# A change to a kernel

A Trainium2 kernel in Tile. Each change is traced through the code before it is run; then its result is given, and at the end why.

## The kernel

This version passes the check below. Parts that the changes do not touch are left out, as marked.

~~~python
import math
from contextlib import ExitStack
import numpy as np
import concourse.bass as bass
import concourse.tile as tile
from concourse import mybir
from concourse._compat import with_exitstack
F32 = mybir.dt.float32
F16 = mybir.dt.float16
BF16 = mybir.dt.bfloat16
I32 = mybir.dt.int32
AF = mybir.ActivationFunctionType
# ... lines 13 to 15 left out
P = 128
C = 128
V = 3 * C
R_CUT = 1.4415
N_RBF = 20
EPS = 1e-05
MAGIC = 12582912.0
TWO_PI = float(np.nextafter(np.float32(2.0 * math.pi), np.float32(0.0)))
NORM = 0.5 * math.sqrt(2.0 / R_CUT)
FEAT = 32
CHUNK = 512
WIN = 32
TPC = CHUNK // P
CPG = P // WIN
# ... lines 30 to 37 stand in the diff
LAG = 2
def by_component(ap):
    return ap.rearrange("p (k c) -> p k c", k=3)
class Shared:
    pass
@with_exitstack
def gnn_resnorm(
# ... lines 45 to 64 left out
):
    nc = tc.nc
    n_nodes, width = x.shape
    n_edges = src.shape[0]
    NB = -(-n_nodes // P)
    tail = n_nodes - (NB - 1) * P
    NCH = -(-n_edges // CHUNK)
    NGR = -(-NCH // CPG)
    NCP = NGR * CPG
    sh = Shared()
    sh.x, sh.src, sh.dst, sh.edge_attr, sh.edge_weight, sh.out = (
        x, src, dst, edge_attr, edge_weight, out,
    )
    sh.n_nodes, sh.width, sh.n_edges, sh.NB, sh.tail = n_nodes, width, n_edges, NB, tail
    sh.NCH, sh.NGR, sh.NCP = NCH, NGR, NCP
    const = ctx.enter_context(tc.tile_pool(name="const", bufs=1))
    fields = ctx.enter_context(tc.tile_pool(name="fields", bufs=1))
    front_scope = ctx.enter_context(ExitStack())
    front = front_scope.enter_context(tc.tile_pool(name="front", bufs=1))
# ... lines 84 to 97 left out
    dst_r = edge_rows(dst, 1, I32, 0, "dst_r")
    src_r = edge_rows(src, 1, I32, 0, "src_r")
    wgt_r = edge_rows(edge_weight, 1, F32, 1.0, "wgt_r")
    att_r = edge_rows(edge_attr, 3, F32, 0.0, "att_r")
    sh.store = const.tile([P, NB * width * 3 // 2], F32, name="store")
    sh.xt = sh.store[:, : NB * width].rearrange("p (b f) -> p b f", f=width)
# ... lines 104 to 110 left out
    def load(ap, shape, name):
        t = const.tile(shape, F32, name=name)
        nc.sync.dma_start(t, ap)
        return t
    room = sh.store[:, NB * width :]
    sh.w1_sb, sh.w3_sb, sh.b3_sb = room[:C, :C], room[:C, C : C + V], room[0:1, C + V : C + 2 * V]
    nc.sync.dma_start(sh.w1_sb, w1)
    sh.b1_sb = load(b1.rearrange("(p o) -> p o", o=1), [C, 1], "b1_sb")
    nc.sync.dma_start(sh.w3_sb, w3)
    nc.sync.dma_start(sh.b3_sb, b3.rearrange("(o f) -> o f", o=1))
    w2_sb = const.tile([P, V], F32)
    for i in range(GROUP):
        nc.sync.dma_start(w2_sb[i * FEAT : i * FEAT + N_RBF, :], w2)
        nc.sync.dma_start(
            w2_sb[i * FEAT + N_RBF : i * FEAT + N_RBF + 1, :], b2.rearrange("(o f) -> o f", o=1)
        )
    sh.w2_sb = w2_sb
    sh.u_sb = load(u, [C, C], "u_sb")
    sh.v_sb = load(v, [C, C], "v_sb")
    sh.wu1_sb = load(wu1.rearrange("(h p) f -> p h f", p=C), [C, 2, C], "wu1_sb")
    sh.bu1_sb = load(bu1.rearrange("(p o) -> p o", o=1), [C, 1], "bu1_sb")
    sh.wu2_sb = const.tile([C, 2, C], F32, name="wu2_sb")
    sh.bu2_sb = const.tile([P, 2, C], F32, name="bu2_sb")
    for h, first in ((0, 0), (1, 2 * C)):
        nc.sync.dma_start(sh.wu2_sb[:, h, :], wu2[:, first : first + C])
        part_of = bass.AP(
# ... lines 137 to 143 stand in the diff
    def numbers(shape, pattern, base, step, name):
        t = const.tile(shape, F32, name=name)
        nc.gpsimd.iota(
            t, pattern=pattern, base=base, channel_multiplier=step,
            allow_small_or_imprecise_dtypes=True,
        )
        return t
    lane = numbers([P, P], [[1, P]], 0, 0, "lane")
# ... lines 152 to 158 stand in the diff
    nc.vector.tensor_copy(dst_f, dst_r)
    base = front.tile([NCP, 1], F32)
    nc.vector.tensor_copy(base, dst_f[:, 0:1])
    local_r = front.tile([NCP, CHUNK], F32)
# ... lines 163 to 177 stand in the diff
    nc.gpsimd.iota(
        real, pattern=[[1, CHUNK]], base=0, channel_multiplier=CHUNK,
        allow_small_or_imprecise_dtypes=True,
    )
    nc.vector.scalar_tensor_tensor(off, real, float(n_edges), off, op0=ALU.is_lt, op1=ALU.mult)
    misses = front.tile([NCP, 1], F32)
    nc.vector.tensor_reduce(misses, off, AX.X, ALU.max)
    ones = const.tile([P, P], F32)
# ... lines 186 to 191 stand in the diff
    sh.src_f = fields.tile([P, NGR, TPC * CPG], F32, name="src_f")
    sh.node = fields.tile([P, NGR], F32, name="node")
    src_f = front.tile([NCP, CHUNK], F32)
    nc.vector.tensor_copy(src_f, src_r)
    missed_i = fields.tile([1, 1], I32)
    with tc.tile_pool(name="ps_front", bufs=3, space=PSUM) as ps_front:
        missed = ps_front.tile([1, 1], F32, bufs=1)
        nc.tensor.matmul(missed, misses, ones[:NCP, 0:1], start=True, stop=True)
        nc.vector.tensor_copy(missed_i, missed)
        def by_tile(t, col, per, to):
            tp = ps_front.tile([P, TPC, P], F32, name="tp")
            view = t.rearrange("c (i e k) -> c i e k", i=TPC, k=per)
            for i in range(TPC):
                nc.tensor.transpose(tp[:, i, :NCP], view[:, i, :, col], ident[:NCP, :NCP])
            nc.scalar.copy(
                to.rearrange("p g (i j) -> p i g j", i=TPC),
                tp[:, :, :NCP].rearrange("p i (g j) -> p i g j", j=CPG),
            )
        by_tile(src_f, 0, 1, sh.src_f)
        nc.vector.tensor_copy(sh.src_i, sh.src_f)
        by_tile(local_r, 0, 1, sh.local)
# ... lines 213 to 218 stand in the diff
            part_i[:, 1:2], part_i[:, 0:1], CPG - 1, None, op0=ALU.bitwise_and
        )
        nc.vector.tensor_scalar(
            part_i[:, 2:3], part_i[:, 0:1], WIN - 1, None, op0=ALU.bitwise_and
        )
        part_f = front.tile([P, 2], F32)
        nc.vector.tensor_copy(part_f, part_i[:, 1:3])
        group_of = front.tile([P, 1], F32)
        nc.vector.tensor_sub(group_of, part, part_f[:, 0:1])
        quarter = numbers([P, P], [[1, CPG], [0, WIN]], 0, 0, "quarter")
        spread = front.tile([NCP, P], F32)
        nc.vector.tensor_scalar(
            spread, quarter[:NCP, :], part_f[:NCP, 0:1], None, op0=ALU.is_equal
        )
        first_chunk = numbers([P, NGR], [[CPG, NGR]], 0, 0, "first_chunk")
        bases = front.tile([NCP, NGR], F32)
        nc.vector.tensor_scalar(
            bases, first_chunk[:NCP, :], group_of[:NCP, :], base, op0=ALU.is_equal, op1=ALU.mult
        )
        node_p = ps_front.tile([P, NGR], F32, bufs=1)
        nc.tensor.matmul(node_p, spread, bases, start=True, stop=True)
        nc.vector.tensor_scalar(sh.node, node_p, part_f[:, 1:2], None, op0=ALU.add)
    sh.table1 = tc.dram_tile([NB * P, V + 2 * C], F32, name="table1")
    sh.table2 = tc.dram_tile([NB * P, width], F32, name="table2")
# ... lines 243 to 248 left out
def turns(nc, rbf, r, half_n, n):
    ratio = rbf.tile([P, n], F32, name="ratio")
    nc.vector.tensor_scalar(ratio, r, 1.0 / R_CUT, 1.0, op0=ALU.mult, op1=ALU.min)
    turn = rbf.tile([P, n, N_RBF + 1], F32, name="turn")
    nc.vector.tensor_mul(
        turn[:, :, :N_RBF],
        ratio[:, :, None].to_broadcast([P, n, N_RBF]),
        half_n[:, None, :].to_broadcast([P, n, N_RBF]),
    )
    nc.vector.tensor_scalar(turn[:, :, N_RBF], ratio, 0.5, 0.25, op0=ALU.mult, op1=ALU.add)
    whole = rbf.tile([P, n, N_RBF + 1], F32, name="whole")
    nc.vector.tensor_scalar(whole, turn, MAGIC, MAGIC, op0=ALU.add, op1=ALU.subtract)
    nc.vector.tensor_sub(turn, turn, whole)
# ... lines 262 to 264 left out
    nc.scalar.activation(wave, turn, AF.Sin, scale=TWO_PI)
# ... lines 266 to 278 left out
def second_table(tc, sh):
    nc = tc.nc
    NB, width, x1, ident = sh.NB, sh.width, sh.x1, sh.ident
    with tc.tile_pool(name="upd1", bufs=1) as one, tc.tile_pool(
        name="upd2", bufs=2
    ) as two, tc.tile_pool(name="ps_upd", bufs=1, space=PSUM) as ps_upd:
# ... lines 285 to 288 left out
        for b in range(NB):
            tp = ps_upd.tile([P, 4, P], F32, name="tp", bufs=2)
# ... lines 291 to 318 left out
            np_ = ps_upd.tile([P, P], F32, name="tp", bufs=2)
# ... lines 320 to 348 left out
def normalize(tc, sh, pool, b, row, y):
# ... lines 350 to 354 left out
    scale = pool.tile([P, 1], F32, name="scale")
# ... lines 356 to 363 left out
def first_table(tc, sh):
    nc = tc.nc
    NB = sh.NB
    with tc.tile_pool(name="node1", bufs=1) as one, tc.tile_pool(
        name="node2", bufs=2
    ) as two, tc.tile_pool(name="ps_node", bufs=2, space=PSUM) as ps_node:
        s_t = one.tile([C, NB * P], F32)
        h_t = one.tile([C, NB * P], F32)
        for b0 in range(0, NB, 4):
            n = min(4, NB - b0)
            cols = slice(b0 * P, (b0 + n) * P)
            tp = ps_node.tile([P, 4 * P], F32)
            for b in range(n):
                nc.tensor.transpose(tp[:, b * P : (b + 1) * P], sh.xt[:, b0 + b, V:], sh.ident)
            nc.vector.tensor_copy(s_t[:, cols], tp[:, : n * P])
# ... lines 379 to 389 left out
def table_row(nc, sh, pp, b, row):
    nc.scalar.copy(row[:, V:], pp[:, C:])
    nc.vector.tensor_mul(
        row[:, :V].rearrange("p (k c) -> p k c", k=3),
        sh.xt[:, b, :V].rearrange("p (c k) -> p k c", k=3),
        pp[:, None, :C].to_broadcast([P, 3, C]),
    )
    nc.sync.dma_start(sh.table1[b * P : (b + 1) * P, :], row)
def windowed(tc, sh):
    nc = tc.nc
    NB, NGR, NCH, width = sh.NB, sh.NGR, sh.NCH, sh.width
    lane, ident = sh.lane, sh.ident
    last_rows = sh.n_edges - (NCH - 1) * CHUNK
# ... lines 403 to 409 stand in the diff
            return 0
        n = CHUNK if c < NCH - 1 else last_rows
        return max(0, min(P, n - i * P))
    batches = [(g, i) for g in range(NGR) for i in range(TPC) if lanes(g, i, 0)]
    NT = len(batches)
    def tiles(g, i):
        return [j for j in range(CPG) if lanes(g, i, j)]
    def runs(g, i):
        out = []
        for j in tiles(g, i):
            if out and lanes(g, i, out[-1][-1]) == lanes(g, i, j):
                out[-1].append(j)
            else:
                out.append([j])
        return [(slice(js[0], js[-1] + 1), len(js), lanes(g, i, js[0])) for js in out]
    def own(b):
        return [g for g in (2 * b, 2 * b + 1) if g < NGR]
    def last_source(b):
        return min(2 * b + 2, NGR - 1)
    def group_rows(g):
        return max(j + 1 for j in range(CPG) if lanes(g, 0, j)) * WIN
    def last_tile(g, j):
        return max(i for i in range(TPC) if lanes(g, i, j))
# ... lines 433 to 439 stand in the diff
        at = NB * width + b * width // 2
        return sh.store[:, at : at + width // 2].bitcast(BF16)
    with tc.tile_pool(name="msg", bufs=4) as pool, tc.tile_pool(
        name="rbf", bufs=1
    ) as rbf, tc.tile_pool(name="ps_work", bufs=1, space=PSUM) as ps_work, tc.tile_pool(
        name="ps_sum", bufs=1, space=PSUM
    ) as ps_sum, tc.manual_schedule():
        number = pool.tile([P, LOW], F16, name="number", bufs=1)
        nc.gpsimd.iota(
# ... lines 449 to 456 stand in the diff
        ratio = every
        quarter = pool.tile([P, 1], F32, name="quarter", bufs=1)
# ... lines 459 to 466 stand in the diff
            nc.vector.scalar_tensor_tensor(inv, every, R_CUT, inv, op0=ALU.is_lt, op1=ALU.mult)
            nc.vector.tensor_scalar(ratio, every, 1.0 / R_CUT, 1.0, op0=ALU.mult, op1=ALU.min)
            nc.vector.memset(quarter, 0.25 * TWO_PI)
            nc.scalar.activation(fade, ratio, AF.Sin, bias=quarter, scale=-0.5 * TWO_PI)
        def fades():
            nc.vector.tensor_scalar(fade, fade, NORM, NORM, op0=ALU.mult, op1=ALU.add)
# ... lines 473 to 511 stand in the diff
                if b > 0:
                    put(slice(P - WIN, P), 2, 2 * b - 1)
                if 2 * b + 2 < NGR:
                    put(slice(0, WIN), 2, 2 * b + 2)
# ... lines 516 to 525 stand in the diff
                    out=rows_t[:n, j, :],
                    out_offset=None,
                    in_=sh.table1,
                    in_offset=bass.IndirectOffsetOnAxis(
                        ap=sh.src_i[:n, g, i * CPG + j : i * CPG + j + 1], axis=0
# ... lines 531 to 550 stand in the diff
            nc.scalar.activation(args, args, AF.Sin, scale=TWO_PI)
        basis = pool.tile([P, EPG, FEAT], F32, name="basis", bufs=1)
        nc.gpsimd.memset(basis[:, :, N_RBF:], 0.0)
        nc.gpsimd.memset(basis[:, :, N_RBF], 1.0)
# ... lines 555 to 561 stand in the diff
            tp = work()
            for i in range(TPC):
                nc.tensor.transpose(
                    tp[:, i * P : (i + 1) * P],
                    basis[:, i * CPG : (i + 1) * CPG, :].rearrange("p t f -> p (t f)"), ident,
                )
            turned[g] = pool.tile([P, TPC, P], F32, name="basis_t", bufs=2)
            nc.scalar.copy(turned[g].rearrange("p i e -> p (i e)"), tp)
        def make_hot(g):
            hot = pool.tile([P, EPG, WIN], F32, name="hot", bufs=2)
            nc.vector.tensor_tensor(
                hot,
                lane[:, None, :WIN].to_broadcast([P, EPG, WIN]),
                sh.local[:, g, :, None].to_broadcast([P, EPG, WIN]),
# ... lines 576 to 578 left out
        def make_spread(g, half):
            if half == 0:
                spread[g] = pool.tile([P, EPG, 3, WIN], F32, name="spread", bufs=2)
            n = EPG // 2
            at = slice(half * n, (half + 1) * n)
            nc.vector.tensor_mul(
                spread[g][:, at],
                hots[g][:, at, None, :].to_broadcast([P, n, 3, WIN]),
                sh.attr[:, g, at, :, None].to_broadcast([P, n, 3, WIN]),
# ... lines 588 to 598 stand in the diff
            nc.scalar.activation(quarter, quarter, AF.Relu, scale=-1.0, bias=1.0)
        def edge_factors(t):
            g, i = batches[t]
            eb = ps_work.tile([P, CPG, BANK], F32, name="eb")
            for j in tiles(g, i):
                rows = slice(j * FEAT, j * FEAT + N_RBF + 1)
                nc.tensor.matmul(
                    eb[:, j, :V], turned[g][rows, i, :], sh.w2_sb[rows, :],
                    start=True, stop=True,
                )
            ebs[t] = eb
        def messages(t):
            g, i = batches[t]
            eb, rows_t = ebs.pop(t), rows_of.pop(t)
            msg = pool.tile([P, CPG, V + 2 * C], F32, name="msg", bufs=2)
            for js, n, m in runs(g, i):
                nc.vector.tensor_mul(msg[:m, js, V:], rows_t[:m, js, V:], eb[:m, js, C:V])
                nc.vector.tensor_mul(
                    msg[:m, js, :V].rearrange("p t (k c) -> p t k c", k=3),
                    rows_t[:m, js, :V].rearrange("p t (k c) -> p t k c", k=3),
                    eb[:m, js, None, :C].to_broadcast([m, n, 3, C]),
                )
            msgs[t] = msg
        def mark_sources(t):
            g, i = batches[t]
            one = pool.tile([P, CPG, LOW], F16, name="one", bufs=2)
            for js, n, m in runs(g, i):
                e = g * EPG + i * CPG + js.start
                shape = [m, n, LOW // 2, 2]
                nc.vector.tensor_tensor(
                    one[:m, js, :].rearrange("p t (l h) -> p t l h", h=2),
                    number[:m, :].rearrange("p (l h) -> p l h", h=2)[:, None].to_broadcast(shape),
                    low[:m, e : e + n, None, :].to_broadcast(shape),
                    op=ALU.is_equal,
                )
            onehots[t] = one
        def add_messages(t):
            g, i = batches[t]
            if i == 0:
                aggs[g] = ps_sum.tile([P, width], F32, name="agg")
            agg, msg, js = aggs[g], msgs.pop(t), tiles(g, i)
            for j in js:
                m = lanes(g, i, j)
                nc.tensor.matmul(
                    agg[j * WIN : (j + 1) * WIN, :], hots[g][:m, i * CPG + j, :],
                    msg[:m, j, :width], start=(i == 0), stop=False, skip_group_check=True,
                )
            for c in range(3):
                for j in js:
                    m = lanes(g, i, j)
                    nc.tensor.matmul(
                        agg[j * WIN : (j + 1) * WIN, c * C : (c + 1) * C],
                        spread[g][:m, i * CPG + j, c, :], msg[:m, j, width:],
                        start=False, stop=(i == last_tile(g, j) and c == 2),
                        skip_group_check=True,
                    )
# ... lines 655 to 723 stand in the diff
        def take_block(b):
            blk, xb = blks.pop(b), sh.xt[:, b, :]
            x1 = pool.tile([P, width], F32, name="x1", bufs=2)
            nc.vector.tensor_add(
                x1[:, :V].rearrange("p (c k) -> p k c", k=3),
                xb[:, :V].rearrange("p (c k) -> p k c", k=3),
                by_component(blk[:, :V]),
            )
            nc.vector.tensor_add(x1[:, V:], xb[:, V:], blk[:, V:])
# ... lines 733 to 756 stand in the diff
            for i in range(4):
                nc.tensor.transpose(
                    tp[:, i * P : (i + 1) * P], x1s[b][:, i * C : (i + 1) * C], ident
                )
            x_t = pool.tile([P, 4, P], F32, name="x_t", bufs=1)
            nc.scalar.copy(x_t.rearrange("p i n -> p (i n)"), tp)
            upd[b] = [x_t]
        def times_u(b):
            (x_t,) = upd[b]
            vu_p = work()
# ... lines 767 to 771 left out
            nc.scalar.copy(vu[:, 0, :], vu_p[:, :V])
            upd[b].append(vu)
        def u_times(b):
            x_t, vu = upd[b]
            vut_p = work()
# ... lines 777 to 780 left out
            nc.scalar.copy(vu[:, 1, :], vut_p[:, :V])
        def times_v(b):
            x_t, vu = upd[b]
            vv_p = work()
# ... lines 785 to 792 left out
            nc.scalar.copy(vv, vv_p[:, :V])
            upd[b].extend((vv, square))
        def over_parts(out, flat, first):
            parts = flat.rearrange("p (c k) -> p k c", k=3)
            for k in range(3):
                lhs, rhs = (parts[:, k, :], ident) if first else (ident, parts[:, k, :])
                nc.tensor.matmul(out, lhs, rhs, start=(first and k == 0), stop=(k == 2))
        def lengths(b):
            square = upd[b].pop()
            tp = work()
# ... lines 803 to 806 left out
        def hidden(b):
            x_t, vu, vv, n_t = upd[b]
            hp = work()
# ... lines 810 to 819 left out
        def factors(b):
            vu, vv, h_t = upd[b]
            sp = work()
            layer(sp[:, :C], h_t, 0, True)
            s1 = pool.tile([P, C], F32, name="s1", bufs=1)
            nc.scalar.copy(s1, sp[:, :C])
            upd[b].append(s1)
        def scale_row(b):
            vu, vv, h_t, s1 = upd[b]
            row = x1s[b][:, :V]
            nc.vector.tensor_mul(
                row.rearrange("p (c k) -> p c k", k=3),
                vu[:, 0, :].rearrange("p (c k) -> p c k", k=3),
                s1[:, :, None].to_broadcast([P, C, 3]),
# ... lines 834 to 837 left out
        def end_row(b):
            h_t, prod = upd.pop(b)
            sp = work()
            layer(sp[:, :C], h_t, 1, False)
            over_parts(sp[:, :C], prod, False)
            nc.scalar.copy(x1s[b][:, V:], sp[:, :C])
            nc.scalar.copy(table2(b, 0), x1s[b])
        def part_row(b, k):
            if k == 1:
                nc.vector.tensor_sub(x1s[b], x1s[b], table2(b, 0))
                nc.scalar.copy(table2(b, 1), x1s[b])
# ... lines 849 to 855 stand in the diff
                return ps_sum.tile([P, width], F32, name="agg")
            name, banks, k = ("adj", 2, n - 1) if n < 3 else ("eb", CPG, n - 3)
            if k == 0:
                of = ps_sum if name == "adj" else ps_work
                held[name] = of.tile([P, banks, BANK], F32, name=name)
            return held[name][:, k, :]
        def five_rows(name, bufs):
            to = pool.tile([P, CPG, V + 2 * C], F32, name=name, bufs=bufs)
            return to.rearrange("p h f -> p (h f)").rearrange("p (n f) -> p n f", f=width)
        def rows_from(ap, first, n):
# ... lines 866 to 872 stand in the diff
                nc.scalar.dma_start(to[: sh.tail, whole, :], sh.x[(NB - 1) * P :, :])
            for k in range(n):
                kept[first + k] = to[:, k, :]
        def load_rest(first):
            n = min(5, NB - first)
            to = five_rows("msg", 2)
            nc.scalar.dma_start(to[:, :n, :], rows_from(resid, first, n))
            for k in range(n):
                b = first + k
                rows = P if b < NB - 1 else sh.tail
                rest[b] = to[:, k, :]
                nc.gpsimd.tensor_add(rest[b][:rows], rest[b][:rows], kept.pop(b)[:rows])
        def add_out(b, first, end):
            if first == 0:
                accs[b] = accumulator(b)
            acc = accs[b]
# ... lines 889 to 895 stand in the diff
            row = rest.pop(b)
            nc.vector.tensor_add(row, row, accs.pop(b))
            normalize(tc, sh, pool, b, row, row)
        last_step = {}
        for t, (g, _) in enumerate(batches):
            last_step[g] = t
        first, early, late, dve = {}, {}, {}, {}
        def at(when, step, fn, *args):
            when.setdefault(step, []).append((fn, args))
        for g in range(NGR):
            at(early, last_step[g] + 1, close_group, g)
        for t, (g, i) in enumerate(batches):
            if g + 1 < NGR:
                if i == 0 and g > 0:
                    at(dve, t, make_spread, g, 1)
                elif i == 1 and g % 2 == 0:
                    at(dve, t, make_turns, g + 1, min(2, NGR - 1 - g))
                elif i == 2:
                    at(dve, t, make_basis, g + 1)
                    at(dve, t, make_hot, g + 1)
                elif i == 3:
                    at(first, t, turn_basis, g + 1)
                    at(dve, t, make_spread, g + 1, 0)
# ... lines 919 to 930 stand in the diff
            at(dve, begin, make_sel, b)
            at(late, begin + 1, sum_block, b)
# ... lines 933 to 943 stand in the diff
            at(early, begin + 8, factors, b)
            at(dve, begin + 8, scale_row, b)
            at(early, begin + 9, end_row, b)
            ends[b] = begin + 9
        for b in range(NB):
            end = ends[b]
            last = end >= NT
            at(dve, end + (0 if last else 1), part_row, b, 1)
            at(dve, end + (0 if last else 2), part_row, b, 2)
        free = last_step[NGR - 1] + 2
        for first_b in range(0, NB, 5):
            at(dve, free, load_x, first_b)
            at(dve, free + 1 if first_b + 5 < NB else ends[NB - 1] - 5, load_rest, first_b)
        old = NB - 2
        units = [(b, a) for a in range(old) for b in range(ACCS)]
        spare = [(when, step) for step in range(free, ends[NB - 1] + 1) for when in (first, early, late)]
        for n, (b, a) in enumerate(units):
            when, step = spare[n * len(spare) // len(units)]
            at(when, step, add_out, b, a, a + 1)
# ... lines 963 to 974 stand in the diff
        cutoffs()
        for k, (b0, n) in enumerate(spans):
            for b in range(n):
                nc.tensor.transpose(tp[:, k, b * P : (b + 1) * P], sh.xt[:, b0 + b, V:], ident)
            nc.scalar.copy(s_t[:, b0 * P : (b0 + n) * P], tp[:, k, : n * P])
        for k, (b0, n) in enumerate(spans):
# ... lines 981 to 993 stand in the diff
            table_factors(nc, sh, pps[b % len(pps)], h_t, b)
            table_row(nc, sh, pps[b % len(pps)], b, row[:, b % 4, :])
            if beside:
                beside.pop(0)()
        turn_basis(0)
        for i in range(TPC):
# ... lines 1000 to 1004 left out
        for t in range(max(*early, *late, *dve) + 1):
# ... lines 1006 to 1011 left out
            run(first, t)
# ... lines 1013 to 1018 left out
            run(late, t)
            run(dve, t)
        for b in range(ACCS):
            add_out(b, old, NB)
        ended = 0
        for b in range(ACCS, NB):
            upto = {0: 1, 1: 3, 2: 3}[b % ACCS]
# ... lines 1026 to 1035 left out
def _general(ctx, tc, sh):
    nc = tc.nc
    n_edges, width, NB = sh.n_edges, sh.width, sh.NB
    lane, ident = sh.lane, sh.ident
    first_table(tc, sh)
    EP = max(p for p in range(1, P + 1) if n_edges % p == 0)
    EJ = n_edges // EP
    NG = n_edges // (GROUP * P) + NB
    NT = NG * GROUP
    edges = ctx.enter_context(tc.tile_pool(name="edges", bufs=1))
    x1 = sh.x1 = sh.xt
    xt = edges.tile([P, NB, width], F32)
# ... lines 1048 to 1053 left out
    sort_pool = sort_scope.enter_context(tc.tile_pool(name="sort", bufs=1))
    dst_i = sort_pool.tile([EP, EJ], I32)
    nc.sync.dma_start(dst_i, sh.dst.rearrange("(p j) -> p j", p=EP))
    src_e = sort_pool.tile([EP, EJ], I32)
    nc.sync.dma_start(src_e, sh.src.rearrange("(p j) -> p j", p=EP))
    attr_e = sort_pool.tile([EP, EJ, 3], F32)
    nc.sync.dma_start(attr_e, sh.edge_attr.rearrange("(p j) k -> p j k", p=EP))
# ... lines 1061 to 1067 stand in the diff
    nc.gpsimd.iota(
        group_no, pattern=[[1, NG]], base=0, channel_multiplier=0,
        allow_small_or_imprecise_dtypes=True,
    )
    zeros = edges.tile([P, width], F32)
    nc.vector.memset(zeros, 0.0)
    records = tc.dram_tile([P * NT, REC], F32, name="records")
    sums1 = tc.dram_tile([NG * P, width], F32, name="sums1")
    sums2 = tc.dram_tile([NG * P, width], F32, name="sums2")
# ... lines 1077 to 1081 left out
    blk_i = sort_pool.tile([EP, EJ], I32)
    nc.vector.tensor_scalar(blk_i, dst_i, 7, None, op0=ALU.logical_shift_right)
    low_i = sort_pool.tile([EP, EJ], I32)
    nc.vector.tensor_scalar(low_i, dst_i, P - 1, None, op0=ALU.bitwise_and)
    rec_e = sort_pool.tile([EP, EJ, REC], F32)
# ... lines 1087 to 1091 left out
    mine = sort_pool.tile([EP, NB, EJ], F32)
    upto = sort_pool.tile([EP, NB, EJ], F32)
    for b in range(NB):
        nc.vector.tensor_scalar(mine[:, b, :], blk_i, float(b), None, op0=ALU.is_equal)
        nc.vector.tensor_tensor_scan(
            upto[:, b, :], ones[:EP, :EJ], mine[:, b, :], 0.0, op0=ALU.mult, op1=ALU.add
        )
    total = sort_pool.tile([EP, NB], F32)
# ... lines 1100 to 1102 left out
    first = sort_pool.tile([EP, NB], F32)
    with tc.tile_pool(name="ps_sort", bufs=1, space=PSUM) as ps_sort:
        rows_before = ps_sort.tile([EP, NB], F32)
        nc.tensor.matmul(rows_before, before[:EP, :EP], total, start=True, stop=True)
        count = ps_sort.tile([P, NB], F32)
        nc.tensor.matmul(count, ones[:EP, :P], total, start=True, stop=True)
        groups_i = edges.tile([P, NB], I32)
# ... lines 1110 to 1126 left out
    slot = sort_pool.tile([EP, EJ], F32)
# ... lines 1128 to 1135 left out
    nc.vector.scalar_tensor_tensor(row_i, lane_i, float(NT), tile_i, op0=ALU.mult, op1=ALU.add)
# ... lines 1137 to 1147 left out
    keep = edges.tile([P, NG], F32)
# ... lines 1149 to 1156 left out
    nc.vector.tensor_scalar(last_i, last_f, sh.part, None, op0=ALU.add)
# ... lines 1158 to 1169 left out
    with tc.tile_pool(name="rbf", bufs=2) as rbf:
# ... lines 1171 to 1174 left out
    def edge_sums(table, sums, begin, finish, add, pool, ps_agg):
        wide = table.shape[1]
        hots, aggs = {}, {}
# ... lines 1178 to 1185 left out
        for step in range(NT + LAG):
            t = step
            if t < NT:
                rows_t = pool.tile([P, wide], F32, name="rows_t", bufs=8)
# ... lines 1190 to 1199 left out
            if t >= 0:
                g, i = divmod(t, GROUP)
                if i == 0:
                    aggs[g] = ps_agg.tile([P, width], F32, name="agg")
# ... lines 1204 to 1218 left out
    with tc.tile_pool(name="msg", bufs=4) as pool, tc.tile_pool(
        name="ps_agg", bufs=2, space=PSUM
    ) as ps_agg, tc.tile_pool(name="ps_eb", bufs=4, space=PSUM) as ps_eb, tc.tile_pool(
        name="ps_bt", bufs=2, space=PSUM
    ) as ps_bt, tc.manual_schedule():
        basis_t, ebs, msgs = {}, {}, {}
        def turn_basis(g):
            tp = ps_bt.tile([P, P], F32, name="tp")
# ... lines 1227 to 1231 left out
        def edge_factors(t):
# ... lines 1233 to 1235 left out
            ebs[t] = ps_eb.tile([P, V], F32, name="eb")
            rows = slice(i * FEAT, i * FEAT + N_RBF + 1)
# ... lines 1238 to 1240 left out
        def begin1(t, rows_t):
# ... lines 1242 to 1247 left out
            for k in range(3):
                nc.scalar.activation(
                    along[:, k * C : (k + 1) * C], msg[:, V + C :], AF.Copy,
                    scale=slots[:, t, k : k + 1],
# ... lines 1252 to 1274 left out
    with tc.tile_pool(name="fin", bufs=3) as pool, tc.tile_pool(
# ... lines 1276 to 1290 left out
def kernel(**inputs):
# ... lines 1292 to 1294 left out
    arrays, args = {}, []
# ... lines 1296 to 1303 left out
    for i, (shape, dtype) in enumerate(_OUTS):
# ... lines 1305 to 1313 left out
~~~

## The check

Each version is built for the chip and then run in the instruction-level simulator with its race detector on. The run must end, and the outputs must be finite and agree with the reference within bounds. A version can fail by a data race, a semaphore race, a deadlock, NaN or inf, wrong values, a read of memory that it has not written, or a refusal by the build. The simulator fills memory that was never written with NaN and refuses most reads of bytes that still belong to an earlier tile. Tile gives a tile its slot at its first write; tiles of one tag take their slots in the order in which the code first writes them, while other ready work may be reordered; a deadlock over slots is found when the kernel is built.

## Change 1, to the kernel above

~~~diff
--- before.py
+++ after.py
@@ -30,8 +30,9 @@
 GSPAN = 64
 MARGIN = 16
 LOW = 256
-PARTS = 4
-FIFTH = 2.0**-11
+PARTS = 5
+SPAN = GSPAN // CPG + 2 * MARGIN
+REACH = GSPAN - GSPAN // CPG + SPAN
 REC = 8
 GROUP = 4
 LEAD = 3
@@ -137,7 +138,7 @@
             tensor=bu2.tensor, offset=bu2.offset + first, ap=[[0, P], [1, C]]
         )
         nc.sync.dma_start(sh.bu2_sb[:, h, :], part_of)
-    diff = const.tile([P, P], I32)
+    diff = front.tile([P, P], I32)
     nc.gpsimd.iota(diff, pattern=[[1, P]], base=0, channel_multiplier=-1)
     ident = const.tile([P, P], F32)
     nc.vector.tensor_scalar(ident, diff, 0.0, None, op0=ALU.is_equal)
@@ -152,7 +153,7 @@
     part = numbers([P, 1], [[0, 1]], 0, 1, "part")
     half_n = numbers([P, N_RBF], [[1, N_RBF]], 1, 0, "half_n")
     nc.vector.tensor_scalar(half_n, half_n, 0.5, None, op0=ALU.mult)
-    sh.diff, sh.ident, sh.lane, sh.part, sh.half_n = diff, ident, lane, part, half_n
+    sh.ident, sh.lane, sh.part, sh.half_n = ident, lane, part, half_n
     warm = const.tile([P, 1], F32, name="warm")
     nc.scalar.activation(warm, part, AF.Silu)
     dst_f = front.tile([NCP, CHUNK], F32)
@@ -163,15 +164,17 @@
     nc.vector.tensor_scalar(local_r, dst_f, base, None, op0=ALU.subtract)
     per_chunk = GSPAN // CPG
     share = front.tile([NCP, 1], F32)
-    nc.vector.tensor_scalar(share, part[:NCP, :], float(per_chunk), None, op0=ALU.mult)
+    nc.vector.tensor_scalar(
+        share, part[:NCP, :], float(per_chunk), float(-MARGIN), op0=ALU.mult, op1=ALU.add
+    )
     away_r = front.tile([NCP, CHUNK], F32)
     nc.vector.tensor_scalar(away_r, dst_f, share, None, op0=ALU.subtract)
     off = front.tile([NCP, CHUNK], F32)
     nc.vector.tensor_scalar(off, local_r, float(WIN - 1), None, op0=ALU.is_gt)
     for values, bound, op in (
         (local_r, 0.0, ALU.is_lt),
-        (away_r, float(-MARGIN), ALU.is_lt),
-        (away_r, float(per_chunk + MARGIN - 1), ALU.is_gt),
+        (away_r, 0.0, ALU.is_lt),
+        (away_r, float(SPAN - 1), ALU.is_gt),
     ):
         nc.vector.scalar_tensor_tensor(off, values, bound, off, op0=op, op1=ALU.max)
     real = front.tile([NCP, CHUNK], F32)
@@ -186,6 +189,7 @@
     nc.vector.memset(ones, 1.0)
     sh.ones = ones
     sh.local = fields.tile([P, NGR, TPC * CPG], F32, name="local")
+    sh.away = fields.tile([P, NGR, TPC * CPG], F32, name="away")
     sh.weight = fields.tile([P, NGR, TPC * CPG], F32, name="weight")
     sh.attr = fields.tile([P, NGR, TPC * CPG, 3], F32, name="attr")
     sh.src_i = fields.tile([P, NGR, TPC * CPG], I32, name="src_i")
@@ -213,6 +217,7 @@
         by_tile(wgt_r, 0, 1, sh.weight)
         for k in range(3):
             by_tile(att_r, k, 3, sh.attr[:, :, :, k])
+        by_tile(away_r, 0, 1, sh.away)
         part_i = front.tile([P, 3], I32)
         nc.vector.tensor_copy(part_i[:, 0:1], part)
         nc.vector.tensor_scalar(
@@ -403,7 +408,8 @@
     NP = NB * P
     BANK = 512
     EPG = TPC * CPG
-    assert NP <= (PARTS + 1) * LOW and P == 2 * GSPAN and MARGIN <= GSPAN // CPG
+    assert NP == PARTS * LOW and P == 2 * GSPAN and MARGIN <= GSPAN // CPG
+    assert LOW == 2 * P and PARTS * REACH <= BANK
     def lanes(g, i, j):
         c = g * CPG + j
         if c >= NCH:
@@ -433,7 +439,8 @@
     resid = tc.dram_tile([NP, width], F32, name="resid")
     counts_scope = ExitStack()
     keep = counts_scope.enter_context(tc.tile_pool(name="keep", bufs=1))
-    counts = keep.tile([P, NB, NB, P], F16, name="counts")
+    counts = keep.tile([P, NB, NGR * GSPAN + REACH], F16, name="counts")
+    by_group = counts.rearrange("s (p h) n -> s h p n", h=2)
     def table2(b, k):
         if k < 2:
             return sh.xt[:, b, k * width // 2 : (k + 1) * width // 2].bitcast(BF16)
@@ -449,8 +456,7 @@
             number, pattern=[[1, LOW]], base=0, channel_multiplier=0,
             allow_small_or_imprecise_dtypes=True,
         )
-        turn = counts.rearrange("s b a n -> s (b a n)").bitcast(F32)[:, : NGR * N_RBF * EPG]
-        turn = turn.rearrange("p (g n t) -> p g n t", n=N_RBF, t=EPG)
+        turn = pool.tile([P, 2, N_RBF, EPG], F32, name="turn", bufs=1)
         NE = NGR * EPG
         every = sh.weight.rearrange("p g t -> p (g t)")
         inv = pool.tile([P, V], F32, name="vv", bufs=1)[:, :NE]
@@ -459,8 +465,7 @@
         fade = pool.tile([P, NE], F32, name="fade", bufs=1)
         src_f = sh.src_f.rearrange("p g t -> p (g t)")
         low = pool.tile([P, NE, 2], F16, name="low", bufs=1)
-        column = pool.tile([P, NE], F32, name="column", bufs=1)
-        fifth_e = pool.tile([P, NE], F32, name="fifth_e", bufs=1)
+        column = sh.away.rearrange("p g t -> p (g t)")
         part = pool.tile([P, V], F32, name="square", bufs=1)[:, :NE]
         def cutoffs():
             nc.vector.reciprocal(inv, every)
@@ -473,39 +478,28 @@
             nc.vector.tensor_mul(fade, fade, inv)
         def split_sources(half):
             if half == 0:
-                nc.vector.tensor_scalar(fifth_e, src_f, PARTS * LOW - 0.5, None, op0=ALU.is_gt)
-                nc.vector.scalar_tensor_tensor(
-                    column, fifth_e, -float(PARTS * LOW), src_f, op0=ALU.mult, op1=ALU.add
-                )
                 nc.vector.tensor_scalar(
-                    part, column, 1.0 / LOW, -0.5 + 0.5 / LOW, op0=ALU.mult, op1=ALU.add
+                    part, src_f, 1.0 / LOW, -0.5 + 0.5 / LOW, op0=ALU.mult, op1=ALU.add
                 )
                 nc.vector.tensor_scalar(part, part, MAGIC, MAGIC, op0=ALU.add, op1=ALU.subtract)
                 return
             nc.vector.scalar_tensor_tensor(
                 low, part[:, :, None].to_broadcast([P, NE, 2]), -float(LOW),
-                column[:, :, None].to_broadcast([P, NE, 2]), op0=ALU.mult, op1=ALU.add,
+                src_f[:, :, None].to_broadcast([P, NE, 2]), op0=ALU.mult, op1=ALU.add,
             )
             nc.vector.scalar_tensor_tensor(
-                column, part, -float(WIN), sh.local.rearrange("p g t -> p (g t)"),
-                op0=ALU.mult, op1=ALU.subtract,
-            )
-            nc.vector.tensor_scalar(fifth_e, fifth_e, 1.0 - FIFTH, None, op0=ALU.mult)
-            nc.vector.scalar_tensor_tensor(
-                column, column, 4.0, fifth_e, op0=ALU.mult, op1=ALU.add
-            )
-        place = pool.tile([P, NB, 3, 2], F16, name="place", bufs=1)
-        beside_s = pool.tile([P, 2, width], F32, name="beside_s", bufs=1)
-        beside_l = pool.tile([P, 2, NP], F16, name="beside_l", bufs=1)
-        nc.gpsimd.memset(beside_s, 0.0)
-        nc.gpsimd.memset(beside_l, 0.0)
+                column, part, -float(SPAN), column, op0=ALU.mult, op1=ALU.subtract
+            )
+        place = pool.tile([P, NB, 3], F32, name="place", bufs=1)
+        flank = pool.tile([P, width], F32, name="flank", bufs=1)
+        nc.gpsimd.memset(flank, 0.0)
         def find_places():
             nc.vector.memset(place, -1.0)
             for b in range(NB):
                 def put(rows, slot, g):
                     nc.vector.tensor_scalar(
-                        place[rows, b, slot, :], sh.node[rows, g : g + 1].to_broadcast([rows.stop - rows.start, 2]),
-                        float(-b * P), None, op0=ALU.add,
+                        place[rows, b, slot : slot + 1], sh.node[rows, g : g + 1], float(-b * P), None,
+                        op0=ALU.add,
                     )
                 for n, g in enumerate(own(b)):
                     put(slice(0, group_rows(g)), n, g)
@@ -516,10 +510,10 @@
         def work():
             return ps_work.tile([P, BANK], F32, name="work")
         rows_of, msgs, onehots, turned, hots, spread = {}, {}, {}, {}, {}, {}
-        aggs, adjs, sums, links, ebs, pairs, both_of = {}, {}, {}, {}, {}, {}, {}
+        aggs, adjs, sums, ebs, pairs = {}, {}, {}, {}, {}
         def gather(t):
             g, i = batches[t]
-            rows_t = pool.tile([P, CPG, V + 2 * C], F32, name="rows_t", bufs=3)
+            rows_t = pool.tile([P, CPG, V + 2 * C], F32, name="rows_t", bufs=4)
             for j in tiles(g, i):
                 n = lanes(g, i, j)
                 nc.gpsimd.indirect_dma_start(
@@ -531,20 +525,14 @@
                     ),
                 )
             rows_of[t] = rows_t
-        def start_turns(g, n):
+        def make_turns(g, n):
             shape = [P, n, N_RBF, EPG]
             share = ratio[:, g * EPG : (g + n) * EPG].rearrange("p (g t) -> p g t", t=EPG)
             nc.vector.tensor_mul(
-                turn[:, g : g + n], share[:, :, None, :].to_broadcast(shape),
+                turn[:, :n], share[:, :, None, :].to_broadcast(shape),
                 sh.half_n[:, None, :, None].to_broadcast(shape),
             )
-        def start_sine(g, k):
-            nc.scalar.activation(
-                turn[:, g:, k, :], ratio[:, g * EPG :].rearrange("p (g t) -> p g t", t=EPG),
-                AF.Copy, scale=0.5 * (k + 1),
-            )
-        def make_turns(g, n):
-            args = turn[:, g : g + n].rearrange("p g n t -> p (g n t)")
+            args = turn[:, :n].rearrange("p g n t -> p (g n t)")
             whole = rbf.tile([P, 2 * N_RBF * EPG], F32, name="whole")[:, : n * N_RBF * EPG]
             nc.vector.tensor_scalar(whole, args, MAGIC, MAGIC, op0=ALU.add, op1=ALU.subtract)
             nc.vector.tensor_sub(args, args, whole)
@@ -555,7 +543,7 @@
         def make_basis(g):
             nc.vector.tensor_mul(
                 basis[:, :, :N_RBF],
-                turn[:, g].rearrange("p n t -> p t n"),
+                turn[:, (g + 1) % 2 if g else 0].rearrange("p n t -> p t n"),
                 fade[:, g * EPG : (g + 1) * EPG, None].to_broadcast([P, EPG, N_RBF]),
             )
         def turn_basis(g):
@@ -588,11 +576,11 @@
             )
         def make_pair(g, i):
             if i == 0:
-                pairs[g] = pool.tile([P, EPG, PARTS * WIN], F16, name="pair", bufs=2)
+                pairs[g] = pool.tile([P, EPG, PARTS * SPAN], F16, name="pair", bufs=2)
             pair = pairs[g]
             for e in range(i * CPG, (i + 1) * CPG):
                 nc.scalar.activation(
-                    pair[:, e, :], number[:, : PARTS * WIN], AF.Abs, scale=4.0,
+                    pair[:, e, :], number[:, : PARTS * SPAN], AF.Abs,
                     bias=column[:, g * EPG + e : g * EPG + e + 1],
                 )
             quarter = pair[:, i * CPG : (i + 1) * CPG, :].rearrange("p t f -> p (t f)")
@@ -655,69 +643,60 @@
         def count_links(t):
             g, i = batches[t]
             if i == 0:
-                adjs[g] = ps_sum.tile([P, PARTS * LOW], F32, name="adj")
+                adjs[g] = ps_sum.tile([P, 2, BANK], F32, name="adj")
             adj, one, js = adjs[g], onehots.pop(t), tiles(g, i)
-            for k in range(PARTS):
-                first = i == 0 and k * LOW % BANK == 0
+            for h in range(2):
+                to = adj[:, h, : PARTS * REACH].rearrange("s (p n) -> s p n", n=REACH)
                 for j in js:
                     m = lanes(g, i, j)
+                    at = j * (GSPAN // CPG)
                     nc.tensor.matmul(
-                        adj[j * WIN : (j + 1) * WIN, k * LOW : (k + 1) * LOW],
-                        pairs[g][:m, i * CPG + j, k * WIN : (k + 1) * WIN], one[:m, j, :],
-                        start=first, stop=(i == last_tile(g, j)), skip_group_check=True,
+                        to[:, :, at : at + SPAN], one[:m, j, h * P : (h + 1) * P],
+                        pairs[g][:m, i * CPG + j, :].rearrange("e (p n) -> e p n", n=SPAN),
+                        start=(i == 0 and j == js[0]), stop=(i == last_tile(g, j)),
+                        skip_group_check=True,
                     )
         def close_group(g):
             rows = group_rows(g)
             t = pool.tile([P, width], F32, name="sums", bufs=3)
             nc.scalar.copy(t[:rows, :], aggs.pop(g)[:rows, :])
             sums[g] = t
-            link = pool.tile([P, NP], F16, name="link", bufs=4)
-            adj = adjs.pop(g)
-            nc.scalar.copy(link[:rows, LOW:BANK], adj[:rows, LOW:BANK])
-            nc.scalar.copy(link[:rows, BANK : PARTS * LOW], adj[:rows, BANK:])
-            links[g] = link
-            both_of[g] = adj
-        def split_first(g):
-            rows, link = group_rows(g), links[g]
-            both = both_of.pop(g)[:rows, :LOW]
-            nc.vector.tensor_scalar(link[:rows, :LOW], both, MAGIC, MAGIC, op0=ALU.add, op1=ALU.subtract)
-            n = NP - PARTS * LOW
-            nc.vector.tensor_sub(
-                link[:rows, PARTS * LOW :], both[:, :n], link[:rows, :n]
-            )
+            adj = adjs[g][:, :, : PARTS * REACH].rearrange("s h (p n) -> s h p n", n=REACH)
+            new, reach = REACH - GSPAN if g else 0, tiles(g, 0)[-1] * GSPAN // CPG + SPAN
+            nc.scalar.copy(
+                by_group[:, :, :, g * GSPAN + new : g * GSPAN + reach], adj[:, :, :, new:reach]
+            )
+        def add_counts(g):
+            adj = adjs.pop(g)[:, :, : PARTS * REACH].rearrange("s h (p n) -> s h p n", n=REACH)
+            if g:
+                to = by_group[:, :, :, g * GSPAN : (g + 1) * GSPAN - (2 * GSPAN - REACH)]
+                nc.vector.tensor_add(to, to, adj[:, :, :, : REACH - GSPAN])
         def hand_over(g):
             if g % 2 == 0 and g > 0:
-                rows, slot = slice(0, WIN), (g // 2 - 1) % 2
+                rows = slice(0, WIN)
             elif g % 2 and (g + 1) // 2 < NB and group_rows(g) == P:
-                rows, slot = slice(P - WIN, P), (g + 1) // 2 % 2
+                rows = slice(P - WIN, P)
             else:
                 return
-            nc.sync.dma_start(beside_s[rows, slot, :], sums[g][rows, :])
-            nc.sync.dma_start(beside_l[rows, slot, :], links[g][rows, :])
+            nc.sync.dma_start(flank[rows, :], sums[g][rows, :])
         sels, x1s = {}, {}
-        def operands(b, of, beside):
-            out = [(n, group_rows(g), of[g]) for n, g in enumerate(own(b))]
-            out.append((2, P, beside[:, b % 2, :]))
-            return out
         def make_sel(b):
-            small = pool.tile([P, 3, P], F16, name="sel_s", bufs=1)
-            shape = [P, 3, P // 2, 2]
+            sel = pool.tile([P, 3, P], F32, name="sel", bufs=1)
             nc.vector.tensor_tensor(
-                small.rearrange("p k (n h) -> p k n h", h=2),
-                number[:, :P].rearrange("p (n h) -> p n h", h=2)[:, None].to_broadcast(shape),
-                place[:, b, :, None, :].to_broadcast(shape),
+                sel,
+                lane[:, None, :].to_broadcast([P, 3, P]),
+                place[:, b, :, None].to_broadcast([P, 3, P]),
                 op=ALU.is_equal,
             )
-            sel = pool.tile([P, 3, P], F32, name="sel", bufs=1)
-            nc.scalar.copy(sel, small)
-            sels[b] = sel, small
+            sels[b] = sel
         blks = {}
         def sum_block(b):
             blk = work()
-            of = operands(b, sums, beside_s)
+            of = [(n, group_rows(g), sums[g]) for n, g in enumerate(own(b))]
+            of.append((2, P, flank))
             for k, (n, rows, t) in enumerate(of):
                 nc.tensor.matmul(
-                    blk, sels[b][0][:rows, n, :], t[:rows, :],
+                    blk, sels[b][:rows, n, :], t[:rows, :],
                     start=(k == 0), stop=(k == len(of) - 1),
                 )
             blks[b] = blk
@@ -733,24 +712,6 @@
             x1s[b] = x1
         def keep_rest(b):
             nc.sync.dma_start(resid[b * P : (b + 1) * P, :], x1s[b])
-        def count_block(b, first):
-            out = work()
-            of = operands(b, links, beside_l)
-            n_src = min(BANK // P, NB - first)
-            for a in range(n_src):
-                for k, (n, rows, t) in enumerate(of):
-                    nc.tensor.matmul(
-                        out[:, a * P : (a + 1) * P],
-                        t[:rows, (first + a) * P : (first + a + 1) * P],
-                        sels[b][1][:rows, n, :], start=(k == 0), stop=(k == len(of) - 1),
-                        skip_group_check=True,
-                    )
-            to = counts[:, b, first : first + n_src, :].rearrange("p a n -> p (a n)")
-            fifth = first * P >= PARTS * LOW
-            assert fifth or (first + n_src) * P <= PARTS * LOW
-            nc.scalar.activation(
-                to, out[:, : n_src * P], AF.Copy, scale=1.0 / FIFTH if fifth else 1.0
-            )
         upd = {}
         def turn_nodes(b):
             tp = work()
@@ -849,7 +810,7 @@
             else:
                 nc.vector.tensor_sub(table2(b, 2), x1s.pop(b), table2(b, 1))
         accs, rest, kept, held = {}, {}, {}, {}
-        ACCS = 1 + PARTS * LOW // BANK + CPG
+        ACCS = 1 + 2 + CPG
         def accumulator(b):
             n = b % ACCS
             if n == 0:
@@ -866,7 +827,7 @@
             return ap[first * P : (first + n) * P, :].rearrange("(n p) f -> p n f", p=P)
         def load_x(first):
             n = min(5, NB - first)
-            to = five_rows("rows_t", 3)
+            to = five_rows("rows_t", 4)
             whole = n if first + n < NB else n - 1
             nc.scalar.dma_start(to[:, :whole, :], rows_from(sh.x, first, whole))
             if whole < n:
@@ -889,7 +850,7 @@
             for a in range(first, end):
                 for k in range(3):
                     nc.tensor.matmul(
-                        acc, counts[:, b, a, :], table2(a, k),
+                        acc, counts[:, a, MARGIN + b * P : MARGIN + (b + 1) * P], table2(a, k),
                         start=(a == 0 and k == 0), stop=(a == NB - 1 and k == 2),
                     )
         def end_out(b):
@@ -919,12 +880,9 @@
                 at(early, t, make_pair, g + 1, i)
         at(dve, last_step[NGR - 2] + 1, make_spread, NGR - 1, 1)
         at(dve, TPC, find_places)
-        at(dve, 0, start_turns, 1, 2)
-        for k in range(N_RBF):
-            at(late, 1 + k * 4 // N_RBF, start_sine, 3, k)
         begin, ends = 0, {}
         for g in range(NGR):
-            at(dve, last_step[g] + 1, split_first, g)
+            at(dve, last_step[g] + 1, add_counts, g)
             at(dve, last_step[g] + (1 if g % 2 == 0 else 6), hand_over, g)
         for b in range(NB):
             begin = max(last_step[last_source(b)] + 1, begin + 5)
@@ -933,11 +891,8 @@
             at(dve, begin + 2, take_block, b)
             at(dve, begin + 3, keep_rest, b)
             at(early, begin + 3, turn_nodes, b)
-            at(late, begin + 3, count_block, b, 0)
             at(early, begin + 4, times_u, b)
-            at(late, begin + 4, count_block, b, BANK // P)
             at(early, begin + 5, u_times, b)
-            at(late, begin + 5, count_block, b, 2 * BANK // P)
             at(early, begin + 6, times_v, b)
             at(early, begin + 7, lengths, b)
             at(late, begin + 7, hidden, b)
@@ -963,12 +918,12 @@
         def run(when, step):
             for fn, args in when.get(step, []):
                 fn(*args)
-        both = pool.tile([P, CPG, V + 2 * C], F32, name="rows_t", bufs=3)
+        both = pool.tile([P, CPG, V + 2 * C], F32, name="rows_t", bufs=4)
         both = both.rearrange("p h f -> p (h f)")
         s_t, h_t = both[:, :NP], both[:, NP : 2 * NP]
         tp = ps_work.tile([P, CPG, BANK], F32, name="eb")
         wk, agg = work(), ps_sum.tile([P, width], F32, name="agg")
-        adj = ps_sum.tile([P, PARTS * LOW], F32, name="adj")
+        adj = ps_sum.tile([P, 2, BANK], F32, name="adj")
         spans = [(b0, min(4, NB - b0)) for b0 in range(0, NB, 4)]
         hps = [tp[:, 3, :], wk, agg]
         assert len(spans) == len(hps)
@@ -981,13 +936,12 @@
             cols = slice(b0 * P, (b0 + n) * P)
             nc.tensor.matmul(hps[k][:, : n * P], sh.w1_sb, s_t[:, cols], start=True, stop=True)
             nc.scalar.activation(h_t[:, cols], hps[k][:, : n * P], AF.Silu, bias=sh.b1_sb)
-        start_turns(0, 1)
         make_turns(0, 1)
         beside = [
             fades, lambda: make_basis(0), lambda: make_hot(0), lambda: make_spread(0, 0),
             lambda: make_spread(0, 1), lambda: split_sources(0), lambda: split_sources(1),
         ]
-        pps = [adj[:, :V], adj[:, BANK : BANK + V], tp[:, 0, :V], tp[:, 1, :V], tp[:, 2, :V]]
+        pps = [adj[:, 0, :V], adj[:, 1, :V], tp[:, 0, :V], tp[:, 1, :V], tp[:, 2, :V]]
         for b in range(NB):
             if b % 4 == 0:
                 row = pool.tile([P, CPG, V + 2 * C], F32, name="msg", bufs=2)
@@ -1061,7 +1015,9 @@
     weight_e = sort_pool.tile([EP, EJ], F32)
     nc.sync.dma_start(weight_e, sh.edge_weight.rearrange("(p j) -> p j", p=EP))
     before = edges.tile([P, P], F32)
-    nc.vector.tensor_scalar(before, sh.diff, 0.0, None, op0=ALU.is_gt)
+    diff = sort_pool.tile([P, P], I32)
+    nc.gpsimd.iota(diff, pattern=[[1, P]], base=0, channel_multiplier=-1)
+    nc.vector.tensor_scalar(before, diff, 0.0, None, op0=ALU.is_gt)
     ones = sort_pool.tile([P, EJ], F32)
     nc.vector.memset(ones, 1.0)
     group_no = edges.tile([P, NG], F32)
~~~

### Trace

1. The diff in order.
 - Constants: `PARTS` 4 to 5, new `SPAN` = 64//4+32 = 48, `REACH` = 64-16+48 = 96, `FIFTH` removed.
 - `diff` moves to `front`, and `sh.diff` goes.
 - `share` absorbs `-MARGIN`, and the bounds on `away_r` shift.
 - `sh.away` is a new field filled by `by_tile`.
 - The asserts change. `counts` becomes [P, NB, NGR*64+96] F16 with the view `by_group`.
 - `turn` is its own tile of two groups. `column` aliases `sh.away`. `place` is F32, and `flank` replaces `beside_s` and `beside_l`.
 - `rows_t` goes from 3 to 4 slots, and `pair` from 128 to 240 columns.
 - `count_links` swaps operands into `adj` [P, 2, 512], the same two banks.
 - `close_group` and `add_counts` write `counts` directly. `link`, `sel_s`, `count_block`, `start_turns` and `start_sine` go.
 - `add_out` indexes `counts` by source block and shifted column. `_general` builds its own `diff`.

2. Sizes. `assert NP == PARTS * LOW` asks for NP = 1280, so NB = 10. The passing code allowed at most 1280. Its `assert len(spans) == len(hps)` with three spans needs NB in 9..12, which leaves 9 or 10. Its split into 1024 plus a fifth part points to 10. Its `turn` view of NGR*1280 bytes had to fit the 25600 bytes of `counts`, so NGR is at most 20. Inputs are not printed, so NCH is not known exactly. `PARTS * REACH` = 480 fits `BANK`.

3. Does the offset arithmetic agree? `away_r` = dst - (16c - 16) = dst - 16c + 16, legal in 0..47. The old test was -16..31, the same set. In `count_links`, chunk j lands at `at = 16j`, so the absolute column is 64g + 16j + away = dst + 16. `add_out` reads from `MARGIN + b * P`. These agree.

4. Is the pair one-hot right? `column = part*(-48) - away`, and `Abs(number + column)` is 0 exactly at part*48 + away. The printed `Relu(1 - x)` gives 1 there and 0 at other integers. `number[:, :240]` lies inside 256. For src 1279, 1279/256 - 0.498 = 4.498, which rounds to 4. For src 256, 0.502 rounds to 1. Dropping `scale=4.0` matches dropping the fifth term. The in-place write of `sh.away` is elementwise, and `by_tile(away_r, ...)` fills it while `front` is open.

5. PSUM bits in `adj`. For each h, the output is 128 partitions by [5, 48] in one bank. The first matmul, `i == 0 and j == js[0]`, clears the bank's bits on all four quadrants. Could a later j accumulate stale data? With j = 1, columns 16..47 of each part have bits set and add, while 48..63 are clear and overwrite. The Trainium skill's PSUM page states that behaviour for a matmul without `first_mm`. No second start falls in that bank for the group, so the sums hold. The operands are F16 with K = m, M = 128 and N = 240, which is legal.

6. Transfer to `counts`. Source = 256p + 128h + s, and `"s (p h) n -> s h p n"` maps block a = 2p+h. Group 0 copies columns 0..95. Group 1 copies 64+32..64+95 and adds local 0..31 onto columns 64..95, which group 0 wrote. Group 10 copies 672..735 and adds 640..671 in the same way. `add_counts` runs in `dve` at `last_step[g] + 1`, after `close_group` in `early`. The removed `split_first` read `adj` at the same step, so its slot is released at the same point of the order. The ACT and DVE accesses share banks, and the tile dependencies on `adj` order them.

7. Are all columns that `add_out` reads written? Block 9 reads up to 16 + 1280 = 1296. With NGR = 20, group 19 writes to 1216 + 16*j_last + 48. For j_last = 2 that is exactly 1296, and for j_last = 3 it is 1312. If the last group held two chunks or fewer it would stop at 1280 or less, and the tail columns would be unwritten. The printed lines do not give the edge count. The extent is enough for 79 or 80 chunks, consistent with 16 nodes per chunk and 1250 or so nodes.

8. `flank` with one slot. Group g ends at step 4g+3. For block b, the rows of group 2b-1 arrive at step 8b+5 and those of 2b+2 at 8b+12. `sum_block(b)` is in `late` at begin+1 = 8b+13. The next write, `hand_over(2b+1)`, is in `dve` at 8b+13, and `run(late, t)` precedes `run(dve, t)`. For b = 8 both are at step 77, in that order. Block 9 has begin 81 and reads at 82, after group 17's rows at 77. Its stale top rows meet `place` = -1, so they are selected by zeros. Block 0 has the memset zeros below. The single slot holds.

9. `turn` ring. `make_turns(g+1, 2)` at even g, step 4g+1, fills slots 0 and 1. `make_basis(1)` takes (1+1)%2 = 0, `make_basis(2)` takes 1 at step 6, and the next refill is at step 9. Group 0 takes 0, from `make_turns(0, 1)`. At g = 18 one group is made, slot 0 for group 19, and (19+1)%2 = 0. Correct.

10. Slots of other tags. Every visible `rows_t` in this pool now says four: gather, `both` and `five_rows`. `sel` of block b is read at 8b+13, before `make_sel(b+1)` at 8b+20. `sums` keeps three: group 2b is last read at 8b+13, and its slot is rewritten at 8b+16. No new wait cycle appears.

11. Selection operands. `place[rows, b, slot : slot + 1]` and `sh.node[rows, g : g + 1]` are both [32, 1] or taller at the same partitions. The F32 `sel` against F32 sums matches the old cast result.

12. Space, change in bytes: counts +1920, `turn` +2560, `column` and `fifth_e` -2560, `sh.away` +1280, `diff` -512, flank against beside -7168, `rows_t` +10240, `pair` +7168, `link` -10240, `sel_s` -768. The net is +1920. A rough sum of visible tiles (const 38720, fields 10368, keep 27520, working pools about 133000 to 137000) comes to about 210 to 213 thousand against about 212,800. Several update tiles are in omitted lines, so the total cannot be closed. This is the open risk.

13. `_general`: `diff` is written by iota in `sort_pool` before `before` reads it, while the pool is open. `sh.diff` has no other visible reader.

14. Weighing. The riskiest new access is the `add_out` read of `counts` up to column 1296, closed by the reach of group 19 when 79 or more chunks exist. Every index, order and bit check closes. The space growth of 1920 bytes and the unseen edge count remain uncertain. The forecast is a pass, with a build refusal for space as the main alternative.

Verdict before the run: it passes the check (chance of passing: 73 in 100).

### Result

The version passed the check. It also gave the right result on a Trainium2 chip.

## Why change 1 passed

A near version read memory that it had not written, or went out of bounds:

~~~text
RuntimeError: Attempt to read data for psum tensor adj_5412 (id: 222) accessed memory that's potentially conflicting with
  - adj_5177 (line 646, id: 210)
~~~

From that version to this one:

~~~diff
--- before.py
+++ after.py
@@ -663,7 +663,7 @@
             sums[g] = t
             adj = adjs[g][:, :, : PARTS * REACH].rearrange("s h (p n) -> s h p n", n=REACH)
-            new = REACH - GSPAN if g else 0
+            new, reach = REACH - GSPAN if g else 0, tiles(g, 0)[-1] * GSPAN // CPG + SPAN
             nc.scalar.copy(
-                by_group[:, :, :, g * GSPAN + new : g * GSPAN + REACH], adj[:, :, :, new:]
+                by_group[:, :, :, g * GSPAN + new : g * GSPAN + reach], adj[:, :, :, new:reach]
             )
         def add_counts(g):
~~~

The easiest place to break is the copy out of `adj` in `close_group` for a group that is not full. In `count_links`, chunk j writes columns 16j to 16j+47 of each part, so a full group writes 0..95. A group whose last chunk is j = 2 writes only 0..79.

`reach = tiles(g, 0)[-1] * GSPAN // CPG + SPAN` gives 2*64//4 + 48 = 80, so `adj[:, :, :, new:reach]` reads 32..79, all written by that group's matmuls. `add_counts` reads 0..31, which j = 0 alone covers with 0..47.

The near version copied `adj[:, :, :, new:]`, that is 32..95, in every group after group 0. Columns 80..95 of a short group were never written under the new tile. `adj` has one slot of two banks, so those bytes still belonged to an earlier `adj` tile. The message names exactly that: `adj_5412` against `adj_5177`, likely the last group and the one before it.

The shorter copy must still fill what `add_out` reads. Group 19 ends at 19*64 + 80 = 1296, and block 9 reads up to `MARGIN + 10 * P` = 1296. The rule is the check's own, seen in the message: most reads may not touch bytes that still belong to an earlier tile, and this copy is one of them.

The trace in hindsight. The forecast was right, but the deciding read was not tested. Step 7 uses `reach` only for the destination: "Are all columns that `add_out` reads written?" Its 1216 + 32 + 48 = 1296 is correct. No step asks whether the `adj` columns being copied were all written by that group's matmuls, and step 6 works through groups 0, 1 and 10, full ones only. 

Step 7 left 79 or 80 chunks open. The near failure needs a short group, and this pass needs 1296 columns filled, so it is 79. Step 12's total rested on left-out lines, and the pass settles that the tiles fit. Step 2 inferred the sizes, which the pass supports through `assert NP == PARTS * LOW`.

To carry over. When matmuls of a ragged last group fill overlapping column windows of a reused PSUM tile, compare the columns copied out with the last window that group really writes, then check that the shorter copy still fills everything later readers take.
